# A deeper ring of one-hot buffers for the small-table lookups of the DLRM tower kernel

A Trainium2 kernel in raw Bass, reviewed for correctness before it was run.

## The reference

~~~python
import numpy as np
import jax
import jax.numpy as jnp
def _softmax(x, axis=-1):
    return jax.nn.softmax(x, axis=axis)
def _gelu(x):
    return jax.nn.gelu(x, approximate=True)
def _silu(x):
    return jax.nn.silu(x)
def _sigmoid(x):
    return jax.nn.sigmoid(x)
def _layernorm(x, axis=-1, eps=1e-05):
    m = jnp.mean(x, axis=axis, keepdims=True)
    v = jnp.var(x, axis=axis, keepdims=True)
    return (x - m) / jnp.sqrt(v + eps)
def _scatter_add(tgt, idx, src, axis=0):
    return tgt.at[idx].add(src)
def _segment_sum(src, seg, n):
    return jax.ops.segment_sum(src, seg, n)
kernel_name = 'mk_dlrm_tower_d1_rec_r8_0c36bf'
def setup_inputs(seed: int=0):
    np.random.seed(seed)
    _w = jnp.asarray
    def _rec_inputs():
        import jax
        import jax.numpy as jnp
        _tk = jax.random.key(seed)
        dense_ctx = jax.random.normal(jax.random.fold_in(_tk, 190), (2048, 16), jnp.float32)
        ids = jnp.stack([jax.random.randint(jax.random.fold_in(_tk, 200 + f), (2048,), 0, v, jnp.int32) for f, v in enumerate([12500, 1250, 1000, 1250, 12500, 125000, 125000, 125000, 1250, 1000, 12500, 1000, 1250, 12500, 1250, 1250])], axis=1)
        tbl_0 = 0.05 * jax.random.normal(jax.random.fold_in(_tk, 500 + 0), (12500, 16), jnp.float32)
        tbl_1 = 0.05 * jax.random.normal(jax.random.fold_in(_tk, 500 + 1), (1250, 16), jnp.float32)
        tbl_2 = 0.05 * jax.random.normal(jax.random.fold_in(_tk, 500 + 2), (1000, 16), jnp.float32)
        tbl_3 = 0.05 * jax.random.normal(jax.random.fold_in(_tk, 500 + 3), (1250, 16), jnp.float32)
        tbl_4 = 0.05 * jax.random.normal(jax.random.fold_in(_tk, 500 + 4), (12500, 16), jnp.float32)
        tbl_5 = 0.05 * jax.random.normal(jax.random.fold_in(_tk, 500 + 5), (125000, 16), jnp.float32)
        tbl_6 = 0.05 * jax.random.normal(jax.random.fold_in(_tk, 500 + 6), (125000, 16), jnp.float32)
        tbl_7 = 0.05 * jax.random.normal(jax.random.fold_in(_tk, 500 + 7), (125000, 16), jnp.float32)
        tbl_8 = 0.05 * jax.random.normal(jax.random.fold_in(_tk, 500 + 8), (1250, 16), jnp.float32)
        tbl_9 = 0.05 * jax.random.normal(jax.random.fold_in(_tk, 500 + 9), (1000, 16), jnp.float32)
        tbl_10 = 0.05 * jax.random.normal(jax.random.fold_in(_tk, 500 + 10), (12500, 16), jnp.float32)
        tbl_11 = 0.05 * jax.random.normal(jax.random.fold_in(_tk, 500 + 11), (1000, 16), jnp.float32)
        tbl_12 = 0.05 * jax.random.normal(jax.random.fold_in(_tk, 500 + 12), (1250, 16), jnp.float32)
        tbl_13 = 0.05 * jax.random.normal(jax.random.fold_in(_tk, 500 + 13), (12500, 16), jnp.float32)
        tbl_14 = 0.05 * jax.random.normal(jax.random.fold_in(_tk, 500 + 14), (1250, 16), jnp.float32)
        tbl_15 = 0.05 * jax.random.normal(jax.random.fold_in(_tk, 500 + 15), (1250, 16), jnp.float32)
        _rk = jax.random.fold_in(_tk, 7)
        r_x0 = -0.000233584 + 0.999828 * jax.random.normal(jax.random.fold_in(_rk, 101), (2048, 39, 16), jnp.float32)
        W_top1 = 0.0606339 * jax.random.normal(jax.random.fold_in(_tk, 801), (272, 512), jnp.float32)
        W_top2 = 0.0441942 * jax.random.normal(jax.random.fold_in(_tk, 802), (512, 256), jnp.float32)
        W_top3 = 0.0625 * jax.random.normal(jax.random.fold_in(_tk, 803), (256, 1), jnp.float32)
        b_top1 = jnp.zeros((512,), jnp.float32)
        b_top2 = jnp.zeros((256,), jnp.float32)
        return (dense_ctx, ids, tbl_0, tbl_1, tbl_2, tbl_3, tbl_4, tbl_5, tbl_6, tbl_7, tbl_8, tbl_9, tbl_10, tbl_11, tbl_12, tbl_13, tbl_14, tbl_15, r_x0, W_top1, b_top1, W_top2, b_top2, W_top3)
    dense_ctx, ids, tbl_0, tbl_1, tbl_2, tbl_3, tbl_4, tbl_5, tbl_6, tbl_7, tbl_8, tbl_9, tbl_10, tbl_11, tbl_12, tbl_13, tbl_14, tbl_15, r_x0, W_top1, b_top1, W_top2, b_top2, W_top3 = _rec_inputs()
    def _L0_rec_setup():
        import jax, jax.numpy as jnp
        import numpy as np
        B, S, F, D, K = (1024, 16, 39, 16, 16)
        key = jax.random.key(seed)
        k1, k2, k3, k4, k5 = jax.random.split(key, 5)
        xl = jax.random.normal(k1, (B, S, D), dtype=jnp.float32)
        x0 = jax.random.normal(k2, (B, F, D), dtype=jnp.float32)
        w = jnp.broadcast_to(jnp.eye(D, dtype=jnp.float32), (K, D, D)) + 0.02 * jax.random.normal(k3, (K, D, D), dtype=jnp.float32)
        alpha = jnp.ones((S * F, K), dtype=jnp.float32) + 0.02 * jax.random.normal(k4, (S * F, K), dtype=jnp.float32)
        hv = jnp.ones((K, D, 1), dtype=jnp.float32) + 0.02 * jax.random.normal(k5, (K, D, 1), dtype=jnp.float32)
        return {'xl': xl, 'x0': x0, 'w': w, 'alpha': alpha, 'hv': hv}
    _L0_rec_all = _L0_rec_setup()
    _L0_rec_in = {k: v for k, v in _L0_rec_all.items() if k in ('w', 'alpha', 'hv')}
    del _L0_rec_all
    return {'dense_ctx': dense_ctx, 'ids': ids, 'tbl_0': tbl_0, 'tbl_1': tbl_1, 'tbl_2': tbl_2, 'tbl_3': tbl_3, 'tbl_4': tbl_4, 'tbl_5': tbl_5, 'tbl_6': tbl_6, 'tbl_7': tbl_7, 'tbl_8': tbl_8, 'tbl_9': tbl_9, 'tbl_10': tbl_10, 'tbl_11': tbl_11, 'tbl_12': tbl_12, 'tbl_13': tbl_13, 'tbl_14': tbl_14, 'tbl_15': tbl_15, 'r_x0': r_x0, 'W_top1': W_top1, 'b_top1': b_top1, 'W_top2': W_top2, 'b_top2': b_top2, 'W_top3': W_top3, 'L0_rec_w': _L0_rec_in['w'], 'L0_rec_alpha': _L0_rec_in['alpha'], 'L0_rec_hv': _L0_rec_in['hv']}
def reference(dense_ctx, ids, tbl_0, tbl_1, tbl_2, tbl_3, tbl_4, tbl_5, tbl_6, tbl_7, tbl_8, tbl_9, tbl_10, tbl_11, tbl_12, tbl_13, tbl_14, tbl_15, r_x0, W_top1, b_top1, W_top2, b_top2, W_top3, L0_rec_w, L0_rec_alpha, L0_rec_hv):
    import jax
    import jax.numpy as jnp
    def _L0_rec_ref(xl, x0, w, alpha, hv):
        import jax, jax.numpy as jnp
        import numpy as np
        B, S, F, D, K = (1024, 16, 39, 16, 16)
        b, s, d = xl.shape
        f = x0.shape[1]
        A = jnp.repeat(x0, s, axis=1)
        Bm = jnp.repeat(xl, f, axis=2).reshape(b, s * f, d)
        out = jnp.einsum('bnh,bnd,nk,khd,kd->bkh', A, Bm, alpha, w, hv[..., 0])
        return out
    e = jnp.stack([tbl_0[ids[:, 0]], tbl_1[ids[:, 1]], tbl_2[ids[:, 2]], tbl_3[ids[:, 3]], tbl_4[ids[:, 4]], tbl_5[ids[:, 5]], tbl_6[ids[:, 6]], tbl_7[ids[:, 7]], tbl_8[ids[:, 8]], tbl_9[ids[:, 9]], tbl_10[ids[:, 10]], tbl_11[ids[:, 11]], tbl_12[ids[:, 12]], tbl_13[ids[:, 13]], tbl_14[ids[:, 14]], tbl_15[ids[:, 15]]], axis=1)
    z = _L0_rec_ref(e, r_x0, L0_rec_w, L0_rec_alpha, L0_rec_hv)
    z = z.reshape(z.shape[0], -1)
    h = jnp.concatenate([z, dense_ctx], axis=1)
    h = jnp.maximum(h @ W_top1 + b_top1, 0.0)
    h = jnp.maximum(h @ W_top2 + b_top2, 0.0)
    y = h @ W_top3
    return y
_drawn_inputs = setup_inputs
def setup_inputs(seed=0):
    import zlib
    import numpy as np
    out = dict(_drawn_inputs(seed))
    spreads = {'b_top1': (0.0, 0.1), 'b_top2': (0.0, 0.1)}
    factors = {}
    for name, (base, spread) in spreads.items():
        noise = np.random.default_rng([zlib.crc32(name.encode()), seed]).standard_normal(out[name].shape)
        drawn = base * np.exp(spread * noise) if base else spread * noise
        out[name] = jnp.asarray(drawn.astype(out[name].dtype))
    for name, factor in factors.items():
        out[name] = (out[name] * factor).astype(out[name].dtype)
    return out
~~~

## The kernel before

This version passed the check below.

~~~python
from contextlib import ExitStack
import numpy as np
import concourse.bass as bass
from concourse import mybir
F32 = mybir.dt.float32
F32R = mybir.dt.float32r
F16 = mybir.dt.float16
BF16 = mybir.dt.bfloat16
I32 = mybir.dt.int32
ALU = mybir.AluOpType
ACT = mybir.ActivationFunctionType
AX_X = mybir.AxisListType.X
P = 128
VOCAB = [12500, 1250, 1000, 1250, 12500, 125000, 125000, 125000, 1250, 1000, 12500, 1000, 1250, 12500, 1250, 1250]
B, F, H, D, K = 2048, 39, 16, 16, 16
S = len(VOCAB)
E = S * D
REP = F
BLOCK = S * D
J = 8
ONE_HOT = [2, 9, 11, 1, 3, 8, 12]
GATHERED = [s for s in range(S) if s not in ONE_HOT]
RC = 125
CHUNKS = [VOCAB[s] // RC for s in ONE_HOT]
CHUNK0 = [sum(CHUNKS[:n]) for n in range(len(ONE_HOT))]
NCHUNK = sum(CHUNKS)
PARTS = 3
TILES = B // P
HALF = B // 2
HT = HALF // P
GB = 256
TPG = GB // P
SLOTS = 6
GROUPS = B // GB
HP = H // 2
F8 = -(-F // 8)
FM = 32
MC = J // 2
NC = MC + 1
EXW = MC * P + P
XLP = (NC + 1) // 2
N1, N2 = 512, 256
DC = 16
def first_value(f):
    return BLOCK * f // REP
def spread_runs():
    runs = []
    for lo, hi in ((0, FM), (FM, F)):
        for odd in (0, 1):
            fs = list(range(lo + odd, hi, 2))
            while fs:
                n = 1
                while n < len(fs) and first_value(fs[n]) == first_value(fs[0]) + 13 * n:
                    n += 1
                n -= n > 1 and first_value(fs[n - 1]) + J > E
                width = min(J, E - first_value(fs[0]))
                runs.append((fs[0], n, first_value(fs[0]), width))
                fs = fs[n:]
    return runs
RUNS = spread_runs()
NSMALL = len(ONE_HOT)
LOOKUPS = [(n, c) for n in range(NSMALL) for c in range(CHUNKS[n])]
LATE_STEPS = 12
def late_lookups(step):
    if not 0 <= step < LATE_STEPS:
        return range(0)
    return range(NCHUNK * step // LATE_STEPS, NCHUNK * (step + 1) // LATE_STEPS)
def shape_constants():
    e = np.arange(F * BLOCK).reshape(F, D, D)
    first = np.array([first_value(f) for f in range(F)])[:, None, None, None]
    slot = (e[:, :, None, :] // REP) == first + np.arange(J)[None, None, :, None]
    slot_mask = np.zeros((F8 * 8, D, P), np.float32)
    slot_mask[0:F] = slot.reshape(F, D, P)
    slot_mask = slot_mask.reshape(F8, P, P).transpose(1, 0, 2).reshape(P, F8 * P)
    slot_block = (np.arange(P)[:, None] // D == np.arange(J)[None]).astype(np.float32)
    rows = np.arange(P)
    half = np.stack([rows // FM % 2 == 0, rows // FM % 2 == 1, rows // 64 == 0, rows // 64 == 1], 1)
    table_row = np.concatenate([np.arange(P)[:, None] * c + np.arange(c) for c in CHUNKS], 1)
    return slot_mask, np.concatenate([slot_block, half, table_row], 1).astype(np.float32)
def dlrm_tower(nc, ids, ids_t, small_tables, tables, x0_g, dense_t, alpha, w_hv, w1z, w1d, w2, b2, w3,
               slot_mask, masks, y):
    with ExitStack() as ctx:
        def sb(name, shape, dt=F32):
            return ctx.enter_context(nc.sbuf_tensor(name, shape, dt))
        def sem(name):
            return ctx.enter_context(nc.semaphore(name))
        ident = sb("ident", [P, P])
        ids_sb = sb("ids_sb", [P, TILES, S], I32)
        e_all = sb("e_all", [P, TILES * E])
        spread = sb("spread", [P, 2, TPG, EXW])
        xl = sb("xl", [P, 2, NC, GB])
        x0_main = sb("x0_main", [P, 2, HP, GB])
        x0_last = sb("x0_last", [P, 2, HP, GB])
        prod = sb("prod", [P, NC, HP, GB])
        coef = sb("coef", [P, NC, HP, 2 * K])
        z_sb = sb("z_sb", [P, 2, 2, GB])
        h1_sb = sb("h1_sb", [P, N1 // P, GB])
        h2_sb = sb("h2_sb", [P, N2 // P, GB])
        y_sb = sb("y_sb", [P, GROUPS, GB // 4])
        dense_sb = sb("dense_sb", [P, B], F32R)
        w1z_sb = sb("w1z_sb", [P, 2, N1])
        w1d_sb = sb("w1d_sb", [P, N1], F32R)
        w2_sb = sb("w2_sb", [P, N1 // P, N2])
        b2_sb = sb("b2_sb", [P, N2 // P])
        w3_sb = sb("w3_sb", [P, N2 // P])
        masks_sb = sb("masks_sb", [P, J + 4 + NCHUNK])
        block_sb, half_sb, row_sb = masks_sb[:, 0:J], masks_sb[:, J:J + 4], masks_sb[0:RC, J + 4:J + 4 + NCHUNK]
        parts = sb("parts", [RC, NCHUNK, PARTS, D], BF16)
        ids_h = sb("ids_h", [RC, NSMALL, B], F16)
        onehot = sb("onehot", [RC, SLOTS, HALF], BF16)
        alpha_sb = sb("alpha_sb", [P, F8, K])
        w_hv_sb = sb("w_hv_sb", [P, K * H + K])
        wh_sb = sb("wh_sb", [P, K, H])
        bsum_sb = sb("bsum_sb", [P, F + 1, K])
        arena = prod[:, :, :, :].rearrange("p c h b -> p (c h b)")
        at = [0]
        def early(n):
            at[0] += n
            assert at[0] <= NC * HP * GB
            return arena[:, at[0] - n:at[0]]
        mask_sb = early(F8 * P)
        alpha_block = early(F8 * 8 * K).rearrange("p (c f k) -> p c f k", c=F8, f=8)
        wblock = early(K * J * H).rearrange("p (k j h) -> p k j h", k=K, j=J)
        blast = early(K * 2 * 8 * J).rearrange("p (k h f j) -> p k h f j", k=K, h=2, j=J)
        table_sb = early(NCHUNK * D)[0:RC, :].rearrange("p (c d) -> p c d", d=D)
        rest_sb = early(NCHUNK * D)[0:RC, :].rearrange("p (c d) -> p c d", d=D)
        ids_i = early(2 * HALF)[0:RC, :].bitcast(I32).rearrange("p (a b) -> p a b", a=2)
        dense_f = [spread[:, a, :, :].rearrange("p t c -> p (t c)")[:, 0:HALF] for a in range(2)]
        w1d_f = z_sb[:, 0, :, :].rearrange("p a b -> p (a b)")
        bank = [ctx.enter_context(nc.psum_tensor(f"bank{i}", [P, 512], F32)) for i in range(8)]
        z_ps = bank[0:2]
        t_ps = bank[2:4]
        h1_ps = bank[4:6]
        h2_ps = h1_ps[1]
        y_ps = h1_ps[0]
        look_ps = bank[6:8]
        b_ps, c_ps, c4_ps = bank[0:2], bank[2], bank[3]
        prep_in = sem("prep_in")
        masks_in = sem("masks_in")
        coef_in = sem("coef_in")
        table_in = sem("table_in")
        mlp_in = sem("mlp_in")
        pads_done = sem("pads_done")
        dense_in = sem("dense_in")
        dense_zeroed = sem("dense_zeroed")
        dense_high = sem("dense_high")
        dense_low = sem("dense_low")
        ident_done = sem("ident_done")
        ids_in = sem("ids_in")
        staged = [sem(f"staged{i}") for i in range(2)]
        ids_ready = sem("ids_ready")
        wh_done = sem("wh_done")
        alpha_spread = sem("alpha_spread")
        bsum_done = sem("bsum_done")
        bsum_copied = sem("bsum_copied")
        lhs_done = sem("lhs_done")
        c_done = sem("c_done")
        coef_done = sem("coef_done")
        split_step = sem("split_step")
        onehot_ready = sem("onehot_ready")
        onehot_used = sem("onehot_used")
        looked_up = sem("looked_up")
        gathered = [sem(f"gathered{i}") for i in range(2)]
        x0_in = [sem(f"x0_in{i}") for i in range(2)]
        spread_ready = sem("spread_ready")
        transposed = sem("transposed")
        xl_ready = sem("xl_ready")
        product_ready = sem("product_ready")
        contracted = sem("contracted")
        z_ready = sem("z_ready")
        h1_summed = sem("h1_summed")
        h1_ready = sem("h1_ready")
        h2_summed = sem("h2_summed")
        h2_ready = sem("h2_ready")
        y_summed = sem("y_summed")
        y_ready = sem("y_ready")
        stored = sem("stored")
        PREP_LOADS, MLP_LOADS, X0_LOADS, DENSE_LOADS = 2, 4, 4, 12
        block = ctx.enter_context(nc.Block())
        @block.sync
        def _(sp):
            sp.dma_start(masks_sb[:, :], masks).then_inc(masks_in, 16)
            sp.dma_start(alpha_sb[:, :, :], alpha.rearrange("(c p) k -> p c k", p=P)).then_inc(prep_in, 16)
            sp.dma_start(mask_sb, slot_mask).then_inc(prep_in, 16)
            sp.dma_start(w_hv_sb[:, :], w_hv.unsqueeze(0).broadcast_to([J, D, K * H + K])).then_inc(coef_in, 16)
            sp.dma_start(table_sb, small_tables.rearrange("p (c d) -> p c d", d=D)).then_inc(table_in, 16)
            sp.wait_ge(dense_zeroed, 3)
            for q in range(4):
                rows = slice(32 * q, 32 * q + DC + 1)
                for a in range(2):
                    sp.dma_start(dense_f[a][rows, :], dense_t[:, a * HALF:(a + 1) * HALF]).then_inc(dense_in, 16)
                sp.dma_start(w1d_f[rows, :], w1d).then_inc(dense_in, 16)
            def load_x0(g, p):
                if g >= 2:
                    sp.wait_ge(product_ready, NC * (g - 1))
                mine = x0_g[g:g + 1]
                for j in range(2):
                    sp.dma_start(x0_main[64 * j:64 * j + 2 * FM, p, :, :],
                                 mine[0, :, 0:FM, :]).then_inc(x0_in[p], 16)
                for odd in range(2):
                    sp.dma_start(x0_last[64 * odd:64 * odd + 64, p, :, :],
                                 mine[0, odd, FM:FM + 8, :].unsqueeze(1).broadcast_to(
                                     [8, J, HP * GB])).then_inc(x0_in[p], 16)
            load_x0(0, 0)
            load_x0(1, 1)
            sp.dma_start(w1z_sb[:, :, :], w1z.rearrange("(a p) n -> p a n", p=P)).then_inc(mlp_in, 16)
            sp.dma_start(w2_sb[:, :, :], w2.rearrange("(a p) n -> p a n", p=P)).then_inc(mlp_in, 16)
            sp.dma_start(w3_sb[:, :], w3.rearrange("(a p) n -> p (a n)", p=P),
                         allow_slow_non_contiguous=True).then_inc(mlp_in, 16)
            for g in range(2, GROUPS):
                load_x0(g, g % 2)
            sp.wait_ge(y_ready, GROUPS)
            sp.dma_start(y.rearrange("(g q b) a -> q g (b a)", g=GROUPS, q=4), y_sb[0:97:32, :, :]).then_inc(stored, 16)
            sp.wait_ge(stored, 16)
        @block.gpsimd
        def _(pool):
            pool.dma_start(ids_sb[:, :, :], ids.rearrange("(t p) s -> p t s", p=P)).then_inc(ids_in, 16)
            pool.memset(ident[:, :], 0.0).then_inc(ident_done, 1)
            pool.wait_ge(ident_done, 1)
            pool.affine_select(out=ident[:, :], in_=ident[:, :], compare_op=ALU.not_equal, fill=1.0, base=0,
                               pattern=[[-1, P]], channel_multiplier=1).then_inc(ident_done, 1)
            pool.wait_ge(ids_in, 16)
            per_group = 16 * TPG * len(GATHERED)
            for g in range(GROUPS):
                if g >= 2:
                    pool.wait_ge(gathered[g % 2], per_group * (g // 2))
                for t in range(g * TPG, (g + 1) * TPG):
                    for s in GATHERED:
                        pool.indirect_dma_start(
                            out=e_all[:, t * E + s * D:t * E + (s + 1) * D], out_offset=None,
                            in_=tables[s], in_offset=bass.IndirectOffsetOnAxis(ap=ids_sb[:, t, s:s + 1], axis=0),
                        ).then_inc(gathered[g % 2], 16)
        @block.scalar
        def _(act):
            def stage_ids(i):
                n, a = i % NSMALL, i // NSMALL
                act.dma_start(ids_i[:, i % 2, :], ids_t[n:n + 1, a * HALF:(a + 1) * HALF].broadcast_to(
                    [RC, HALF])).then_inc(staged[i % 2], 16)
            def cast_ids(i):
                n, a = i % NSMALL, i // NSMALL
                act.wait_ge(staged[i % 2], 16 * (i // 2 + 1))
                act.activation(ids_h[:, n, a * HALF:(a + 1) * HALF], ids_i[:, i % 2, :], ACT.Copy).then_inc(ids_ready, 1)
                if i + 2 < 2 * NSMALL:
                    act.wait_ge(ids_ready, i + 1)
                    stage_ids(i + 2)
            stage_ids(0)
            stage_ids(1)
            act.dma_start(b2_sb[:, :], b2.rearrange("(a p) -> p a", p=P), allow_slow_non_contiguous=True).then_inc(mlp_in, 16)
            for i in range(NSMALL):
                cast_ids(i)
            act.wait_ge(dense_in, 16 * DENSE_LOADS)
            for a in range(2):
                act.activation(dense_sb[:, a * HALF:(a + 1) * HALF], dense_f[a], ACT.Copy).then_inc(dense_high, 1)
            act.activation(w1d_sb[:, :], w1d_f, ACT.Copy).then_inc(dense_high, 1)
            for i in range(NSMALL, 2 * NSMALL):
                cast_ids(i)
            def spread_group(g, p):
                act.wait_ge(gathered[p], 16 * TPG * len(GATHERED) * (g // 2 + 1))
                act.wait_ge(looked_up, NSMALL * (g // (GROUPS // 2) + 1))
                last = None
                for f0, count, i0, width in RUNS:
                    for odd in range(2):
                        src = window(g, i0, count, width)
                        if f0 < FM:
                            dst = spread[:, p, :, 0:MC * P].rearrange("p t (j h f) -> p t j h f", j=J, h=2)[
                                :, :, 0:width, odd, f0:f0 + 2 * count - 1:2]
                        else:
                            dst = spread[:, p, :, MC * P:EXW].rearrange("p t (h f j) -> p t h f j", h=2, f=8)[
                                :, :, odd, f0 - FM:f0 - FM + 2 * count - 1:2, 0:width].rearrange("p t f j -> p t j f")
                        last = act.activation(dst, src, ACT.Copy)
                last.then_inc(spread_ready, 1)
            def window(g, i0, count, width):
                first = e_all[:, g * TPG * E + i0:g * TPG * E + i0 + 1]
                return bass.AP(first.tensor, first.offset, [list(first.ap[0]), [E, TPG], [1, width], [13, count]])
            def copy_xl(g, p):
                for i in range(XLP):
                    act.wait_ge(transposed, XLP * g + (i + 1))
                    n = min(2, NC - 2 * i)
                    act.activation(xl[:, p, 2 * i:2 * i + n, :],
                                   t_ps[(p + i) % 2][:, 0:n * GB].rearrange("p (a b) -> p a b", a=n),
                                   ACT.Copy).then_inc(xl_ready, 1)
            def relu1(m):
                for i in range(2):
                    act.wait_ge(h1_summed, 2 * m + (i + 1))
                    act.activation(h1_sb[:, 2 * i:2 * i + 2, :],
                                   h1_ps[i][:, :].rearrange("p (a b) -> p a b", a=2), ACT.Relu).then_inc(h1_ready, 1)
            def relu2(m):
                act.wait_ge(h2_summed, m + 1)
                for a in range(2):
                    act.activation(h2_sb[:, a, :], h2_ps[:, a * GB:(a + 1) * GB], ACT.Relu,
                                   bias=b2_sb[:, a:a + 1]).then_inc(h2_ready, 1)
            def copy_y(m):
                act.wait_ge(y_summed, m + 1)
                act.activation(y_sb[:, m, :], y_ps[:, 0:GB // 4], ACT.Copy).then_inc(y_ready, 1)
            def copy_z(g, p):
                act.wait_ge(contracted, NC * (g + 1))
                act.activation(z_sb[:, p, :, :], z_ps[p][:, :].rearrange("p (a b) -> p a b", a=2),
                               ACT.Copy).then_inc(z_ready, 1)
            act.wait_ge(pads_done, 1)
            act.wait_ge(mlp_in, 16 * MLP_LOADS)
            spread_group(0, 0)
            copy_xl(0, 0)
            spread_group(1, 1)
            for g in range(GROUPS):
                p = g % 2
                if g < GROUPS - 1:
                    copy_xl(g + 1, 1 - p)
                if g > 0:
                    relu1(g - 1)
                if g < GROUPS - 2:
                    spread_group(g + 2, p)
                if g > 0:
                    relu2(g - 1)
                    copy_y(g - 1)
                copy_z(g, p)
            relu1(GROUPS - 1)
            relu2(GROUPS - 1)
            copy_y(GROUPS - 1)
        @block.vector
        def _(dve):
            for a in range(2):
                dve.memset(dense_f[a], 0.0).then_inc(dense_zeroed, 1)
            dve.memset(w1d_f, 0.0).then_inc(dense_zeroed, 1)
            def split_dense():
                dve.wait_ge(dense_high, 3)
                for a in range(2):
                    cols = slice(a * HALF, (a + 1) * HALF)
                    dve.tensor_tensor(dense_sb[64:P, cols], dense_f[a][64:P, :], dense_sb[64:P, cols],
                                      ALU.subtract).then_inc(dense_low, 1)
                for q in (32, 96):
                    dve.tensor_tensor(w1d_sb[q:q + 32, :], w1d_f[q:q + 32, :], w1d_sb[q:q + 32, :],
                                      ALU.subtract).then_inc(dense_low, 1)
                dve.wait_ge(dense_low, 4)
                pads = spread[:, :, :, MC * P:EXW].rearrange("p a t (h c) -> p (a t) h c", h=2)
                dve.memset(pads[:, :, :, (F - FM) * J - 1:64], 0.0).then_inc(pads_done, 1)
            def split_tables():
                dve.wait_ge(table_in, 16)
                dve.tensor_copy(parts[:, :, 0, :], table_sb).then_inc(split_step, 1)
                dve.wait_ge(split_step, 1)
                dve.tensor_tensor(rest_sb, table_sb, parts[:, :, 0, :], ALU.subtract).then_inc(split_step, 1)
                dve.wait_ge(split_step, 2)
                dve.tensor_copy(parts[:, :, 1, :], rest_sb).then_inc(split_step, 1)
                dve.wait_ge(split_step, 3)
                dve.tensor_tensor(parts[:, :, 2, :], rest_sb, parts[:, :, 1, :], ALU.subtract).then_inc(split_step, 1)
            def spread_alpha():
                dve.wait_ge(prep_in, 16 * PREP_LOADS)
                dve.tensor_tensor(alpha_block, alpha_sb[:, :, :].unsqueeze(2).broadcast_to([P, F8, 8, K]),
                                  block_sb.unsqueeze(1).unsqueeze(3).broadcast_to([P, F8, 8, K]),
                                  ALU.mult).then_inc(alpha_spread, 1)
            def coef_operands():
                dve.wait_ge(coef_in, 16)
                dve.tensor_tensor(wh_sb[:, :, :], w_hv_sb[:, 0:K * H].rearrange("p (k h) -> p k h", k=K),
                                  w_hv_sb[:, K * H:].unsqueeze(2).broadcast_to([P, K, H]), ALU.mult).then_inc(wh_done, 1)
                dve.wait_ge(wh_done, 1)
                dve.tensor_tensor(wblock, wh_sb[:, :, :].unsqueeze(2).broadcast_to([P, K, J, H]),
                                  block_sb.unsqueeze(1).unsqueeze(3).broadcast_to([P, K, J, H]),
                                  ALU.mult).then_inc(lhs_done, 1)
                dve.wait_ge(bsum_done, 1)
                dve.tensor_copy(bsum_sb[:, 0:FM, :],
                                b_ps[0][:, :].rearrange("p (f k) -> p f k", k=K)).then_inc(bsum_copied, 1)
                dve.tensor_copy(bsum_sb[:, FM:FM + 8, :],
                                b_ps[1][:, 0:8 * K].rearrange("p (f k) -> p f k", k=K)).then_inc(bsum_copied, 1)
                dve.wait_ge(bsum_copied, 2)
                for h in range(2):
                    dve.tensor_tensor(
                        blast[:, :, h, :, :], bsum_sb[:, FM:FM + 8, :].rearrange("p f k -> p k f").unsqueeze(3).broadcast_to([P, K, 8, J]),
                        block_sb.unsqueeze(1).unsqueeze(2).broadcast_to([P, K, 8, J]), ALU.mult).then_inc(lhs_done, 1)
            def copy_coef():
                dve.wait_ge(c_done, 1)
                for h in range(2):
                    dve.tensor_scalar(
                        coef[:, 0:MC, :, h * K:(h + 1) * K].rearrange("p c a k -> p (c a) k"),
                        c_ps[:, :].rearrange("p (k c) -> p c k", k=K), half_sb[:, h:h + 1], None,
                        ALU.mult).then_inc(coef_done, 1)
                    dve.tensor_scalar(
                        coef[:, MC, :, h * K:(h + 1) * K],
                        c4_ps[:, 0:K * H].rearrange("p (k a h) -> p h a k", k=K, h=2)[:, h], half_sb[:, 2 + h:3 + h], None,
                        ALU.mult).then_inc(coef_done, 1)
            def make_onehot(a, i):
                n, c = LOOKUPS[i]
                at = a * NCHUNK + i
                if at >= SLOTS:
                    dve.wait_ge(onehot_used, at - SLOTS + 1)
                if c == 0:
                    dve.wait_ge(ids_ready, a * NSMALL + n + 1)
                dve.tensor_scalar(onehot[:, at % SLOTS, :], ids_h[:, n, a * HALF:(a + 1) * HALF],
                                  row_sb[:, i:i + 1], None, ALU.is_equal).then_inc(onehot_ready, 1)
            def take_rows(a, n):
                dve.wait_ge(onehot_used, a * NCHUNK + CHUNK0[n] + CHUNKS[n])
                s = ONE_HOT[n]
                dve.tensor_reduce(
                    e_all[:, :].rearrange("p (t i) -> p t i", i=E)[:, a * HT:(a + 1) * HT, s * D:(s + 1) * D],
                    look_ps[(a * NSMALL + n) % 2][:, 0:HT * PARTS * D].rearrange("p (t c d) -> p t d c", t=HT, c=PARTS),
                    AX_X, ALU.add).then_inc(looked_up, 1)
            def lookup_step(a, i):
                make_onehot(a, i)
                n, c = LOOKUPS[i]
                if n > 0 and c == SLOTS:
                    take_rows(a, n - 1)
            dve.wait_ge(masks_in, 16)
            spread_alpha()
            coef_operands()
            split_tables()
            for i, (n, c) in enumerate(LOOKUPS):
                lookup_step(0, i)
                if (n, c) == (1, CHUNKS[1] - 1):
                    copy_coef()
                if (n, c) == (3, CHUNKS[3] - 1):
                    split_dense()
            take_rows(0, NSMALL - 1)
            for g in range(GROUPS):
                p = g % 2
                dve.wait_ge(x0_in[p], 16 * X0_LOADS * (g // 2 + 1))
                for c in range(NC):
                    dve.wait_ge(xl_ready, XLP * g + (c // 2 + 1))
                    if g > 0:
                        dve.wait_ge(contracted, NC * (g - 1) + (c + 1))
                    x0 = x0_main if c < MC else x0_last
                    dve.tensor_tensor(prod[:, c, :, :], x0[:, p, :, :],
                                      xl[:, p, c, :].unsqueeze(1).broadcast_to([P, HP, GB]),
                                      ALU.mult).then_inc(product_ready, 1)
                    for i in late_lookups(NC * g + c - 1):
                        lookup_step(1, i)
                    if NC * g + c == LATE_STEPS:
                        take_rows(1, NSMALL - 1)
        @block.tensor
        def _(pe):
            def sum_alpha():
                pe.wait_ge(prep_in, 16 * PREP_LOADS)
                pe.wait_ge(alpha_spread, 1)
                for c in range(F8):
                    last = pe.matmul(b_ps[c // 4][:, c % 4 * P:(c % 4 + 1) * P], mask_sb[:, c * P:(c + 1) * P],
                                     alpha_block[:, c, :, :].rearrange("p f k -> p (f k)"), start=True, stop=True)
                last.then_inc(bsum_done, 1)
            def make_coef(k):
                if k == 0:
                    pe.wait_ge(bsum_copied, 2)
                    pe.wait_ge(lhs_done, 3)
                for j in range(2):
                    for odd in range(2):
                        row = 64 * j + 32 * odd
                        pe.matmul(c_ps[row:row + FM, k * MC * HP:(k + 1) * MC * HP], bsum_sb[:, 0:FM, k],
                                  wblock[:, k, j::2, odd::2], start=True, stop=True)
                last = pe.matmul(c4_ps[:, k * H:(k + 1) * H], blast[:, k, :, :, :].rearrange("p h f j -> p (h f j)"),
                                 wh_sb[:, k, :], start=True, stop=True)
                if k == K - 1:
                    last.then_inc(c_done, 1)
            def look_up(a, i):
                n, c = LOOKUPS[i]
                at = a * NCHUNK + i
                turn = a * NSMALL + n
                if c == 0 and turn >= 2:
                    pe.wait_ge(looked_up, turn - 1)
                pe.wait_ge(onehot_ready, at + 1)
                for t in range(HT):
                    last = pe.matmul(look_ps[turn % 2][:, t * PARTS * D:(t + 1) * PARTS * D],
                                     onehot[:, at % SLOTS, t * P:(t + 1) * P],
                                     parts[:, i, :, :].rearrange("p c d -> p (c d)"),
                                     start=(c == 0 and t == 0), stop=(c == CHUNKS[n] - 1), skip_group_check=True)
                last.then_inc(onehot_used, 1)
            sum_alpha()
            for k in range(K):
                make_coef(k)
            pe.wait_ge(split_step, 4)
            for i in range(NCHUNK):
                look_up(0, i)
            def transpose_values(g, p):
                pe.wait_ge(spread_ready, g + 1)
                for i in range(XLP):
                    if g > 0 or i >= 2:
                        pe.wait_ge(xl_ready, XLP * g + (i - 1))
                    for c in range(2 * i, min(2 * i + 2, NC)):
                        for t in range(TPG):
                            col = c % 2 * GB + t * P
                            last = pe.transpose(t_ps[(p + i) % 2][:, col:col + P],
                                                spread[:, p, t, c * P:(c + 1) * P], ident[:, :])
                    last.then_inc(transposed, 1)
            def contract(g, p, c):
                pe.wait_ge(product_ready, NC * g + (c + 1))
                for a in range(2):
                    for q in range(4):
                        last = pe.matmul(z_ps[p][32 * q:32 * q + 32, a * GB:(a + 1) * GB], coef[:, c, 4 * a + q, :],
                                         prod[:, c, 4 * a + q, :], start=(c == 0 and a == 0), stop=(c == NC - 1),
                                         skip_group_check=True)
                last.then_inc(contracted, 1)
            def layer1(m, p, i):
                if m > 0 and i == 0:
                    pe.wait_ge(y_ready, m)
                for a in range(2):
                    out = h1_ps[i][:, a * GB:(a + 1) * GB]
                    cols = slice((2 * i + a) * P, (2 * i + a + 1) * P)
                    pe.matmul(out, w1d_sb[:, cols], dense_sb[:, m * GB:(m + 1) * GB], start=True, stop=False)
                    pe.matmul(out, w1z_sb[:, 0, cols], z_sb[:, p, 0, :], start=False, stop=False)
                    last = pe.matmul(out, w1z_sb[:, 1, cols], z_sb[:, p, 1, :], start=False, stop=True)
                last.then_inc(h1_summed, 1)
            def layer2(m):
                pe.wait_ge(h1_ready, 2 * m + 2)
                for a in range(2):
                    for c in range(N1 // P):
                        last = pe.matmul(h2_ps[:, a * GB:(a + 1) * GB], w2_sb[:, c, a * P:(a + 1) * P],
                                         h1_sb[:, c, :], start=(c == 0), stop=(c == N1 // P - 1))
                last.then_inc(h2_summed, 1)
            def layer3(m):
                pe.wait_ge(h2_ready, 2 * m + 2)
                for a in range(2):
                    for q in range(4):
                        last = pe.matmul(y_ps[32 * q:32 * q + 1, 0:GB // 4], w3_sb[:, a:a + 1],
                                         h2_sb[:, a, q * (GB // 4):(q + 1) * (GB // 4)], start=(a == 0), stop=(a == 1))
                last.then_inc(y_summed, 1)
            pe.wait_ge(ident_done, 2)
            pe.wait_ge(coef_done, 4)
            pe.wait_ge(mlp_in, 16 * (MLP_LOADS))
            pe.wait_ge(dense_low, 4)
            transpose_values(0, 0)
            for g in range(GROUPS):
                p = g % 2
                if g < GROUPS - 1:
                    transpose_values(g + 1, 1 - p)
                for c in range(NC):
                    contract(g, p, c)
                    if g > 0 and c == 0:
                        pe.wait_ge(z_ready, g)
                    if g > 0 and c < 2:
                        layer1(g - 1, 1 - p, c)
                    if g > 0 and c == 3:
                        layer2(g - 1)
                    for i in late_lookups(NC * g + c):
                        look_up(1, i)
                if g > 0:
                    layer3(g - 1)
            pe.wait_ge(z_ready, GROUPS)
            m, p = GROUPS - 1, (GROUPS - 1) % 2
            layer1(m, p, 0)
            layer1(m, p, 1)
            layer2(m)
            layer3(m)
def kernel(dense_ctx, ids, r_x0, W_top1, b_top1, W_top2, b_top2, W_top3, L0_rec_w, L0_rec_alpha, L0_rec_hv, **tables):
    import numpy as _np
    import concourse.bacc as _bacc
    from concourse import mybir as _mybir
    from concourse.bass_utils import run_bass_kernel_spmd as _run
    flat = lambda a: _np.ascontiguousarray(_np.asarray(a))
    ids, w1, hv = flat(ids), flat(W_top1), flat(L0_rec_hv)
    slot_mask, masks = shape_constants()
    x0 = _np.zeros((B, FM + 8, H), _np.float32)
    x0[:, 0:F] = flat(r_x0)
    arrays = {
        "ids": ids,
        "ids_t": flat(ids[:, ONE_HOT].T),
        **{f"tbl_{s}": flat(tables[f"tbl_{s}"]) for s in GATHERED},
        "x0_g": flat(x0.reshape(GROUPS, GB, FM + 8, HP, 2).transpose(0, 4, 2, 3, 1).reshape(GROUPS, 2, FM + 8, HP * GB)),
        "small_tables": _np.concatenate([flat(tables[f"tbl_{s}"]).reshape(RC, -1) for s in ONE_HOT], 1),
        "dense_t": _np.concatenate([flat(dense_ctx).T, _np.ones((1, B), _np.float32)], 0),
        "alpha": _np.concatenate([flat(L0_rec_alpha), _np.zeros(((8 * F8 - F) * S, K), _np.float32)], 0),
        "w_hv": _np.concatenate([flat(L0_rec_w).transpose(2, 0, 1).reshape(D, K * H), hv[:, :, 0].T], 1),
        "w1z": flat(w1[:K * H].reshape(K, H, N1).transpose(1, 0, 2).reshape(K * H, N1)),
        "w1d": _np.concatenate([w1[K * H:], flat(b_top1)[None]], 0),
        "w2": flat(W_top2),
        "b2": flat(b_top2),
        "w3": flat(W_top3),
        "slot_mask": slot_mask,
        "masks": masks,
    }
    nc = _bacc.Bacc("TRN2", target_bir_lowering=False, num_devices=1)
    aps = {n: nc.dram_tensor(n, a.shape, _mybir.dt.from_np(a.dtype), kind="ExternalInput").ap() for n, a in arrays.items()}
    table_aps = {s: aps.pop(f"tbl_{s}") for s in GATHERED}
    y = nc.dram_tensor("y", (B, 1), _mybir.dt.float32, kind="ExternalOutput").ap()
    dlrm_tower(nc, tables=table_aps, y=y, **aps)
    return _run(nc, [arrays], core_ids=[0]).results[0]["y"]
~~~

## The change

The seven small embedding tables are looked up by matmul. VectorE builds a one-hot matrix per 125-row chunk in a ring of `SLOTS` buffers, TensorE multiplies each by the split table rows into one of two PSUM banks, and VectorE then sums the three parts into `e_all`. The change deepens the ring from six to eight buffers. VectorE may then run two more chunks ahead of TensorE, which should smooth out the handoff between the two engines at a cost of 4 KiB of SBUF per partition.

~~~diff
--- before.py
+++ after.py
@@ -29,9 +29,9 @@
 HALF = B // 2
 HT = HALF // P
 GB = 256
 TPG = GB // P
-SLOTS = 6
+SLOTS = 8
 GROUPS = B // GB
 HP = H // 2
 F8 = -(-F // 8)
 FM = 32
~~~

## The check

The check is the build for the chip, then a run in the instruction-level simulator with its race detector on. The run must end, and the outputs must be finite and agree with the reference within bounds. The ways it can end:

A. it passes
B. a data race: two accesses to the same memory (SBUF, PSUM or DRAM) that nothing orders, a PSUM bank conflict among them
C. a semaphore race: a wait that different increments can meet, or an increment or clear that is not ordered with a wait and can change what the wait sees
D. deadlock or hang: instructions wait on each other for ever, whether the build finds the cycle, the simulator stops, or the run times out
E. NaN or inf turns up in an output or on the way
F. wrong values: finite, but they differ from the reference by more than the check allows
G. a read of memory that was never written or still holds another tile's data, or an access out of bounds
H. the build refuses the kernel: no space, an operand or instruction that the hardware rules do not allow, or a check of the builder such as low-precision accumulation
I. the chip stops the program with an error

## The review, before the run

`SLOTS` has three uses: the shape of `onehot`, the reuse guard in `make_onehot`, and the test in `lookup_step` that places `take_rows`.

**SBUF space.** `onehot` grows from 12288 to 16384 bytes per partition. The largest other tensors are `prod` 40960, `ids_h` 28672, and `e_all`, `x0_main` and `x0_last` at 16384 each. All tensors together come to about 204.5 KB, up from 200.4 KB. The Trainium skill's SBUF page gives about 208 KiB (212992 bytes) usable, so this fits. The `arena` does not depend on `SLOTS`.

**Ring reuse.** Slot `at % 8` is rewritten only after `dve.wait_ge(onehot_used, at - SLOTS + 1)`. That count means lookup `at - 8` has finished its matmuls. Safe. TensorE reads a slot only after `pe.wait_ge(onehot_ready, at + 1)`. Safe.

**Placement of `take_rows`, the least trusted place.** The test is `if n > 0 and c == SLOTS: take_rows(a, n - 1)`. `CHUNKS` is the vocabulary divided by 125. For `ONE_HOT = [2, 9, 11, 1, 3, 8, 12]` that gives 8, 8, 8, 10, 10, 10, 10, so `NCHUNK` is 64.
- For n = 1 and n = 2, `c` runs from 0 to 7. With six slots, `c == 6` was reached. With eight, `c == 8` never is.
- `take_rows(a, 0)` and `take_rows(a, 1)` are therefore never emitted.
- The first call emitted is `take_rows(0, 2)`, at n = 3, c = 8, which is lookup 24 + 8 = 32.

**Counts on `looked_up`.** `take_rows` is its only producer. Each half now gives 5 increments instead of 7. TensorE's bank guard is `if c == 0 and turn >= 2: pe.wait_ge(looked_up, turn - 1)`.

Trace of the first half:
1. TensorE runs lookups 0 to 15 (n = 0 and 1) and brings `onehot_used` to 16.
2. At lookup 16 (n = 2, c = 0, turn = 2) it waits for `looked_up >= 1`.
3. VectorE makes one-hots up to `at = 23`, whose guard asks for `onehot_used >= 16`, which is met.
4. At `at = 24` the guard asks for `onehot_used >= 17`. Only TensorE's lookup 16 can supply that.
5. VectorE's first increment of `looked_up` comes after lookup 32, behind this wait.

Each engine now waits on the other for ever. ScalarE stops at `act.wait_ge(pads_done, 1)`, because `split_dense` comes after lookup 33. SyncE stops in `load_x0(2, 0)` on `product_ready`. GpSimd can finish its gathers, but nothing it does raises either count.

If the waits were somehow met, table columns for slots 2 and 9 in `e_all` would never be written. ScalarE's `act.wait_ge(looked_up, NSMALL * ...)` would also ask for 7 against 5 supplied. The hang comes before both.

**Races before the stall.** The TensorE wait that blocks is the one that protects `look_ps[0]` from being overwritten, so no bank is hit unsafely. `copy_coef` runs after lookup 15, behind `c_done`. The sum-of-alpha and coefficient banks are used as before. The dense staging copies on ScalarE wait on `dense_in` and complete. None of this changed from the passing version.

**Operands and numerics.** The one-hot shapes, dtypes and start partitions are unchanged. `take_rows` keeps its layout. Nothing new here.

**Remedy.** The placement step should not be the ring depth. A fixed step such as 6, or any `c` no greater than `min(CHUNKS) - 1 = 7` at which the previous table's last matmul can still finish, restores all 14 calls.

Chances: A 1%, B 1%, C 1%, D 93%, E 0.5%, F 0.5%, G 1%, H 2%, I 0%.

Forecast: D.

## The result

The version deadlocked.

~~~text
DeadlockException: Deadlock detected!
simulate(): machine quiescent with 5 timeline(s) still parked — deadlock:
  core 0 I-1584: parked on SemWait { wait: SyncWait { sync_type: semaphore, id: 125, ant_name: Some("looked_up"), wait_mode: sem_ge_imm, wait_value: Some(1), wait_reg: None }, receive_overhead_ns: 12 }
  core 0 I-3346: parked on SemWait { wait: SyncWait { sync_type: semaphore, id: 96, ant_name: Some("barrier_Pool_Activation_PE_DVE_SP_gather"), wait_mode: sem_ge_imm, wait_value: Some(4), wait_reg: None }, receive_overhead_ns: 8 }
  core 0 I-624: parked on SemWait { wait: SyncWait { sync_type: semaphore, id: 105, ant_name: Some("pads_done"), wait_mode: sem_ge_imm, wait_value: Some(1), wait_reg: None }, receive_overhead_ns: 4 }
  core 0 I-82: parked on SemWait { wait: SyncWait { sync_type: semaphore, id: 133, ant_name: Some("product_ready"), wait_mode: sem_ge_imm, wait_value: Some(5), wait_reg: None }, receive_overhead_ns: 0 }
  core 0 I-979: parked on SemWait { wait: SyncWait { sync_type: semaphore, id: 124, ant_name: Some("onehot_used"), wait_mode: sem_ge_imm, wait_value: Some(17), wait_reg: None }, receive_overhead_ns: 11 }
  Core 0: DVE waits for PE, PE waits for DVE.
  Core 0: DVE is stuck at I-979 (EventSemaphore, just before kernel.py:386): onehot_used (Sem124) is 16 and must be >= 17. PE I-1592 (Matmult, kernel.py:456) would add 1, but comes 8 instructions after I-1584, where PE is stuck; 111 more instructions would add to it.
  Core 0: PE is stuck at I-1584 (EventSemaphore, just before kernel.py:456): looked_up (Sem125) is 0 and must be >= 1. DVE I-998 (TensorReduce, kernel.py:391) would add 1, but comes 10 instructions after I-979, where DVE is stuck; 9 more instructions would add to it.
  Core 0: ACT is stuck at I-624 (EventSemaphore, just before kernel.py:270): pads_done (Sem105) is 0 and must be >= 1. DVE I-1007 (Memset, kernel.py:335) would add 1, but comes 16 instructions after I-979, where DVE is stuck.
  Core 0: PL is stuck at I-3346 (EventSemaphore, just after kernel.py:229): barrier_Pool_Activation_PE_DVE_SP_gather (Sem96) is 0 and must be >= 4. ACT I-3337 (Drain, just after kernel.py:294) would add 1, but comes 210 instructions after I-624, where ACT is stuck; 3 more instructions would add to it.
  Core 0: SP is stuck at I-82 (DMACopy, kernel.py:198): product_ready (Sem133) is 0 and must be >= 5. DVE I-1081 (TensorTensor, kernel.py:419) would add 1, but comes 55 instructions after I-979, where DVE is stuck; 39 more instructions would add to it.
~~~

## The repair

A later version passed the same check. Against the failing version:

~~~diff
--- before.py
+++ after.py
@@ -395,7 +395,7 @@
             def lookup_step(a, i):
                 make_onehot(a, i)
                 n, c = LOOKUPS[i]
-                if n > 0 and c == SLOTS:
+                if n > 0 and c == 3:
                     take_rows(a, n - 1)
             dve.wait_ge(masks_in, 16)
             spread_alpha()
~~~

## Why

**The fault.** The diff changes `SLOTS` from 6 to 8. `SLOTS` is the ring depth, and it is also the placement test in `lookup_step`: `if n > 0 and c == SLOTS:` followed by `take_rows(a, n - 1)`. `CHUNKS` is 8, 8, 8, 10, 10, 10, 10. For the 8-chunk tables `c` ends at 7, so with a depth of 8 the test never holds for n = 1 or n = 2. `take_rows(a, 0)` and `take_rows(a, 1)` are never emitted. With a depth of 6, `c == 6` occurred in every table.

**Counts.** Each half now emits `take_rows` for n - 1 = 2, 3, 4 and 5, plus the explicit call for table 6. That is 5 increments of `looked_up` instead of 7, or 10 over both halves. The report agrees: it names one DVE instruction that would add to `looked_up` and says "9 more instructions would add to it".

**Order of events.**
1. TensorE finishes lookups 0 to 15, which are tables 0 and 1. `onehot_used` reaches 16, the value printed.
2. TensorE's next lookup is 16, with n = 2, c = 0 and turn = 2. In code order `pe.wait_ge(looked_up, turn - 1)` comes first, asking for 1. The matmuls follow, and the increment of `onehot_used` to 17 comes last.
3. VectorE passes the guards up to `at = 23`, which asks for 16. At `at = 24` (n = 3, c = 0) the guard `dve.wait_ge(onehot_used, at - SLOTS + 1)` asks for 17.
4. In VectorE's code order the first emitted `take_rows` stands after lookup 32 (n = 3, c = 8), behind that guard.

VectorE holds the increment TensorE needs, behind a wait for TensorE. TensorE holds the increment VectorE needs, behind a wait for VectorE. The report states this cycle: I-979 comes before I-998 on VectorE, and I-1584 comes before I-1592 on TensorE.

The other parked engines follow from it. ScalarE waits for `pads_done`, which `split_dense` raises after lookup 33. SyncE waits for `product_ready` at 5, in the first guarded `load_x0`. GpSimd has reached the closing barrier.

**The repair.** One line changes: the test becomes `c == 3`. Every table has at least 8 chunks, so the test holds once for each of n = 1 to 6. With the explicit last call, each half has 7 increments again, which matches the ScalarE wait on `NSMALL * (g // (GROUPS // 2) + 1)`.

The new place creates no cycle of its own. `take_rows(a, n - 1)` waits until the lookups of table n - 1 are used, and their one-hots were all made earlier in VectorE's order. The bank guard in front of those lookups needs the sums only up to table n - 3, which are emitted earlier still.

This cures the fault, because the missing reductions are emitted again; no wait was loosened. The version that passed keeps eight slots, so ring depth alone was not at fault.

**What is not settled.** The runs do not show whether `c == 6` with eight slots would also pass; the same argument covers it (not run). Nor do they show whether the deeper ring is faster. The columns of `e_all` for tables 2 and 9, which the failing version never writes, were not reached by any reader.

## On a chip

It would hang on a chip too (not run): TensorE and VectorE are each parked on a semaphore that only the other's later instruction raises. This rests on the code, and on the Trainium skill's page "Debugging Trainium Hangs", which lists an unsatisfiable set of semaphore waits among the causes of kernel hangs.

## The review in hindsight

The review forecast D and named the cause. The deciding step was to put numbers to `CHUNKS` and compare them with the new test: "With eight, `c == 8` never is." It then followed both engines to the pair of waits that the tool printed, `looked_up` at 1 on TensorE and `onehot_used` at 17 on VectorE. Its account of ScalarE, SyncE and GpSimd matches the report as well, and its count of 5 increments per half agrees with the tool's total of 10.

One small flaw: "`SLOTS` has three uses" is not the full list. `at % SLOTS` also picks the slot in `make_onehot` and again in `look_up` on TensorE. Both engines use the same expression, so the conclusion on ring reuse stands, but a search for the constant should list every use.

Its remedy, a step independent of ring depth and at most 7, includes the `c == 3` of the repair.

## What to carry to other kernels

When a buffer depth changes, find every use of the constant and ask of each whether it means the depth or something else, such as a position in a loop. An equality test against a loop counter silently drops its action once the constant passes the end of the shortest trip, so compare it with the smallest trip count. Then recount each semaphore's increments against its waits, and check whether the first increment left stands behind a wait on its own consumer.
